# A change to a kernel

A Trainium2 kernel in raw Bass. Each change is traced through the code before it is run; then its result is given, and at the end why.

## The kernel

This version passes the check below. Parts that the changes do not touch are left out, as marked.

~~~python
import math
import numpy as np
import concourse.bass as bass
from concourse import mybir
from contextlib import ExitStack
def vit_tower_kernel(nc, x_t, gamma_t, tok_pack, aug_pack, up_pack, wide_pack, b2_rows, rpb_rev, out):
    fp32 = mybir.dt.float32
    bf16 = mybir.dt.bfloat16
    ALU = mybir.AluOpType
    ACT = mybir.ActivationFunctionType
    AX = mybir.AxisListType.X
    P = 128
    D, N_ALL = x_t.shape
    T = gamma_t.shape[0]
    B = N_ALL // T
    NT = T // P
    HALF = T // 2
    NH, RPB = rpb_rev.shape
    DH = D // NH
    G = B * NH
    PARTS = 3
    E = b2_rows.shape[0] // PARTS
    HID = wide_pack.shape[0]
    TERMS = 6
    ROWS = TERMS * DH
    UPPER = P // 2
    MAXROWS = ROWS + PARTS
    RING = 4
    VC = 32
    FW = 2 * P
# ... lines 31 to 37 stand in the diff
    UNITS = B * E
    TILES = (slice(0, (B - 1) * NT), slice((B - 1) * NT, B * NT))
    ds = bass.ds
    qk_scratch = nc.dram_tensor("qk_parts", [2, G, DH, TERMS, T], bf16).ap()
    v_scratch = nc.dram_tensor("v_padded", [G, P, NT * VC], fp32).ap()
    o_scratch = nc.dram_tensor("outputs", [G, VC, T], fp32).ap()
    r_scratch = nc.dram_tensor("inverse_sums", [G, T], fp32).ap()
# ... lines 45 to 48 left out
    with ctx:
        def sb(name, shape, dt):
            return ctx.enter_context(nc.sbuf_tensor(name, shape, dt))
        def sem(name):
# ... lines 53 to 66 stand in the diff
        w2_s = wide_w[:, 0:E * D].rearrange("p (e d) -> p e d", e=E)
        bo_b = wide_w[:, E * D:E * D + D]
        alpha = wide_w[:, E * D + D:E * D + D + 1]
        proj_s = wide_w[:, E * D + D + 1:E * D + 2 * D + 1]
        proj_b, gam_c, bet_c = (wide_w[:, E * D + 2 * D + i:E * D + 2 * D + i + 1] for i in (1, 2, 3))
        br_b = wide_w[:, E * D + 2 * D + 4:E * D + 2 * D + 4 + E]
        b1_s = wide_w[:, E * D + 2 * D + 4 + E:E * D + 2 * D + 4 + 2 * E]
# ... lines 74 to 81 stand in the diff
        rpb_s = sb("rpb_s", [NH, RPB], fp32)
        f_diff = sb("f_diff", [NH, FW], fp32)
        f_rest = sb("f_rest", [NH, FW], fp32)
        f_p = sb("f_p", [NH, PARTS, FW], bf16)
        ident = sb("ident", [P, P], fp32)
# ... lines 87 to 93 left out
        inv_d2 = sb("inv_d2", [P, NT], fp32)
        eps2_s = sb("eps2_s", [P, NT], fp32)
# ... lines 96 to 105 stand in the diff
        h_all = sb("h_all", [P, B * NT, D], fp32)
        xc = sb("xc", [P, 2, NT, D], fp32)
        sq = sb("sq", [P, NT, D], fp32)
        hn = sb("hn", [P, 2, NT, D], fp32)
        mean = sb("mean", [P, 2, NT], fp32)
        nmean = sb("nmean", [P, 2, NT], fp32)
        var = sb("var", [P, 2, NT], fp32)
# ... lines 113 to 120 stand in the diff
        qk_l = sb("qk_l", [P, T], bf16)
        v_pad = sb("v_pad", [P, NH, NT, VC], fp32)
        q_ring = sb("q_ring", [P, RING, T], bf16)
# ... lines 124 to 129 left out
        SQ = VC
        max_p = sb("max_p", [P, 2, SQ], bf16)
# ... lines 132 to 161 left out
        ps = ctx.enter_context(nc.psum_tensor("ps", [P, 8, 512], fp32))
        tok_w_loaded = sem("tok_w_loaded")
        wide_loaded = sem("wide_loaded")
        small_loaded = sem("small_loaded")
        aug_loaded = sem("aug_loaded")
        x_loaded = [sem(f"x_loaded{b}") for b in range(B)]
        gamma_loaded = [sem(f"gamma_loaded{i}") for i in range(NT // 2)]
        pool_seq = sem("pool_seq")
        dve_seq = sem("dve_seq")
        act_seq = sem("act_seq")
# ... lines 172 to 179 stand in the diff
        b2_ready = sem("b2_ready")
# ... lines 181 to 191 stand in the diff
        tok_summed = sem("tok_summed")
        ret_copied = sem("ret_copied")
        y_turned = sem("y_turned")
        y_read = sem("y_read")
        h_ready = sem("h_ready")
# ... lines 197 to 201 left out
        hn_ready = sem("hn_ready")
        hn_turned = sem("hn_turned")
# ... lines 204 to 211 stand in the diff
        qk_l_ready = sem("qk_l_ready")
        v_pad_ready = sem("v_pad_ready")
        qk_stored = [sem(f"qk_stored{i}") for i in range(PARTS)]
        v_stored = sem("v_stored")
        operands = [sem(f"operands{u}") for u in range(RING)]
# ... lines 217 to 234 left out
        diag_ready = sem("diag_ready")
        bias_spread = sem("bias_spread")
        bias_kept = sem("bias_kept")
# ... lines 238 to 263 left out
        y_seq = sem("y_seq")
        out_stored = [sem(f"out_stored{i}") for i in range(2)]
        N_OPERANDS = 5
# ... lines 267 to 270 left out
        Q_TERMS = (slice(0, 3), slice(3, 6, 2), slice(4, 5))
        K_TERMS = (slice(2, 5), slice(0, 6, 5), slice(1, 2))
        def proj_bank(b):
# ... lines 274 to 301 stand in the diff
            for b in range(B):
                sp.dma_start(f_scratch[NH * b:NH * b + NH, :, :], f_p[:, :, :]).then_inc(f_stored, 16)
            def load_operands(g, u):
                for j in range(2):
                    rows = slice(UPPER * j, UPPER * j + ROWS)
                    for qk, ring in ((1, k_ring), (0, q_ring)):
                        sp.dma_start(ring[rows, u, :],
                                     qk_scratch[qk, ds(g, 1), :, :, :].rearrange("o d i t -> (o d i) t")
                                     ).then_inc(operands[u], 16)
                f_g = f_scratch[ds(g, 1), :, :]
                sp.dma_start(x_ring[:, u, :, :],
                             bass.AP(tensor=f_g.tensor, offset=f_g.offset, ap=[[1, P], [FW, PARTS], [1, P]])
                             ).then_inc(operands[u], 16)
# ... lines 315 to 413 left out
            for b in range(B):
                halves = 2 if b == B - 1 else 1
                rows = NT // halves
                for i in range(halves):
                    sp.wait_ge(out_ready, b + 1 + i)
                    cols = slice(NT // 2 // halves * i, NT // 2 // halves * (i + 1))
                    for j in range(2):
                        first = NT * b + NT // 2 * j
# ... lines 422 to 427 left out
        def _(pool):
# ... lines 429 to 438 left out
            ones_where(ident[:, :], 0, [[-1, P]], 1).then_inc(ident_ready, 1)
            for m, value in ((f_diff[:, :], 0.0), (b2_p[:, :, :, :], 0.0),
                             (k_ring[UPPER // 2:UPPER, :, :], 1.0), (k_ring[UPPER + UPPER // 2:P, :, :], 1.0)):
# ... lines 442 to 448 stand in the diff
            pool.wait_ge(pads_ready, 1)
# ... lines 450 to 456 left out
            gp.memset(ones_done[:, :], 0.0).then_inc(consts_ready, 1)
            pool.wait_ge(wide_loaded, 16)
            pool.wait_ge(ident_ready, 1)
            gp.tensor_scalar(proj_diag[:, :], ident[0:D, 0:D], proj_b[0:D, :], None, ALU.mult).then_inc(diag_ready, 1)
            pool.wait_ge(tables_ready, 1)
            def power(n):
                par = n % 2
                over, add = (inv_d, eps_s) if n < B else (inv_d2, eps2_s)
                pool.wait_ge(var_ready, n + 1)
                gp.tensor_tensor(varm[:, par, :], var[:, par, :], over[:, :], ALU.mult).then_inc(vare_ready, 1)
                pool.wait_ge(vare_ready, n * 2 + 1)
                gp.tensor_tensor(vare[:, par, :], varm[:, par, :], add[:, :], ALU.add).then_inc(vare_ready, 1)
# ... lines 469 to 501 left out
            def square_late(b):
# ... lines 503 to 505 left out
                gp.tensor_tensor(sq[:, :, :], xc[:, n % 2, :, :], xc[:, n % 2, :, :], ALU.mult).then_inc(sq_ready, 1)
# ... lines 507 to 521 left out
        def _(act):
            A = nc.scalar
            def square(n):
                act.wait_ge(xc_ready, n + 1)
                act.wait_ge(var_ready, n)
# ... lines 527 to 594 stand in the diff
                act.wait_ge(o_stored[v % 2], it * 32 + 16 * (-1, 0, 0, 1)[u] + 1)
                A.activation(o_t[:, v % 2, :], ps[:, PVB, 0:2 * P], ACT.Copy).then_inc(o_copied[v], 1)
            def attend_act(it, first, last):
# ... lines 598 to 636 left out
            def weights_copy(b):
                act.wait_ge(w_turned, 2)
                A.activation(wt[:, b, :], ps[:, 7, :].bitcast(bf16)[:, 0:HALF], ACT.Copy).then_inc(w_t_copied, 1)
# ... lines 640 to 651 left out
        def _(dve):
            V = nc.vector
            def chain(counter, base):
                count = [0]
                def step(ins):
                    count[0] += 1
                    ins.then_inc(counter, 1)
# ... lines 659 to 677 stand in the diff
                step(V.tensor_scalar(f_diff[:, P:P + RPB], rpb_s[:, :], rpb_s[:, 0:1], None, ALU.subtract))
                step(V.tensor_copy(f_p[:, 0, :], f_diff[:, :]))
                step(V.tensor_tensor(f_rest[:, :], f_diff[:, :], f_p[:, 0, :], ALU.subtract))
                step(V.tensor_copy(f_p[:, 1, :], f_rest[:, :]))
                V.tensor_tensor(f_p[:, 2, :], f_rest[:, :], f_p[:, 1, :], ALU.subtract).then_inc(f_ready, 1)
                for j in range(2):
                    rows = slice(UPPER * j, UPPER * j + PARTS * E)
# ... lines 685 to 688 left out
                    V.tensor_tensor(p2, b2_rest[rows, :], p1, ALU.subtract).then_inc(b2_ready, 1)
            def over_d(m):
                return m.rearrange("p (m o) -> p m o", o=1).to_broadcast([P, NT, D])
            def norm_center(src, n):
                par = n % 2
                step = chain(norm_seq, 2 * n)
                step(V.tensor_reduce(mean[:, par, :], src, AX, ALU.add))
                step(V.tensor_scalar(nmean[:, par, :], mean[:, par, :], -1.0 / D, None, ALU.mult))
                V.tensor_tensor(xc[:, par, :, :], src, over_d(nmean[:, par, :]), ALU.add).then_inc(xc_ready, 1)
            def norm_var(n):
                dve.wait_ge(sq_ready, n + 1)
                V.tensor_reduce(var[:, n % 2, :], sq[:, :, :], AX, ALU.add).then_inc(var_ready, 1)
# ... lines 701 to 714 stand in the diff
                bank = S1A + 2 * (s % 2)
                V.tensor_reduce(nmax[:, par, s:s + 1], ps[:, bank:bank + 2, :].rearrange("p a n -> p (a n)"),
                                AX, ALU.max, negate=True).then_inc(s1_reduced[s % 2], 1)
            def turn_maxima(n, par, sent):
                dve.wait_ge(max_split, n + 1)
                if sent is not None:
# ... lines 721 to 780 stand in the diff
            def add_residual(b):
                h_b = h_all[:, NT * b:NT * (b + 1), :]
                dve.wait_ge(proj_done, b + 1)
                dve.wait_ge(h_biased, b + 1)
                V.tensor_tensor(h_b, h_b, ps[:, proj_bank(b), :].rearrange("p (m d) -> p m d", d=D),
                                ALU.add).then_inc(res_seq, 1)
# ... lines 787 to 791 left out
            def scale(b):
                norm_scale(B + b)
            def norm_affine(b):
                dve.wait_ge(xn_turned, b + 1)
                V.tensor_scalar(xf[:, b, :], ps[:, 1, :], gam_c, bet_c, ALU.mult, ALU.add).then_inc(xf_ready, 1)
# ... lines 797 to 902 left out
            for k in range(UNITS):
# ... lines 904 to 907 left out
                V.tensor_tensor(hid_w[:, k % 2, :], hid[:, k % 2, :],
                                ps[:, 4:6, :].rearrange("p a n -> p (a n)"), ALU.mult).then_inc(hid_scaled, 1)
# ... lines 910 to 916 left out
        def _(pe):
            mm = nc.tensor.matmul
            def turn_four(dst_bank, src, done):
                for c in range(NT // 2):
                    last = nc.tensor.transpose(ps[:, dst_bank, P * c:P * (c + 1)], src[:, P * c:P * (c + 1)],
                                               ident[:, :])
                last.then_inc(done, 1)
            def turn(src, bank, done):
                for m in range(NT):
                    c = m % (NT // 2)
                    last = nc.tensor.transpose(ps[0:D, bank + m // (NT // 2), P * c:P * (c + 1)], src(m), ident[:, :])
                last.then_inc(done, 1)
# ... lines 929 to 984 stand in the diff
                return mm(ps[:, bank + j, :], q_ring[rows, u, P * s:P * (s + 1)],
                          k_ring[rows, u, HALF * j:HALF * (j + 1)], start=True, stop=(s > 0 or j == 0))
            def scores_upper(g, s, u):
                pe.wait_ge(s1_reduced[s % 2], g * (NT // 2) + s // 2)
                scores_by_query(g, s, u, 1)
            def scores_lower(g, s, u):
                bank = S1A + 2 * (s % 2)
                last = scores_by_query(g, s, u, 0)
                if s == 0:
                    for i in range(PARTS):
                        last = mm(ps[:, bank + 1, HALF - P:HALF], flip_b[:, :], x_ring[:, u, i, :],
                                  start=False, stop=(i == PARTS - 1))
# ... lines 997 to 1062 stand in the diff
                corner = s == NT - 1 and j == 0
                rows = slice(UPPER * j, UPPER * j + MAXROWS)
# ... lines 1065 to 1266 left out
    def twice(w):
        return np.concatenate([w.reshape(w.shape[0], -1)] * 2, axis=0)
# ... lines 1269 to 1292 left out
        args.append(nc.dram_tensor(name, v.shape, mybir.dt.from_np(v.dtype), kind="ExternalInput").ap())
# ... lines 1294 to 1297 left out
~~~

## The check

Each version is built for the chip and then run in the instruction-level simulator with its race detector on. The run must end, and the outputs must be finite and agree with the reference within bounds. A version can fail by a data race, a semaphore race, a deadlock, NaN or inf, wrong values, a read of memory that it has not written, or a refusal by the build. The simulator fills memory that was never written with NaN and refuses most reads of bytes that still belong to an earlier tile.

## Change 1, to the kernel above

~~~diff
--- before.py
+++ after.py
@@ -31,7 +31,6 @@
     CH = 512
     NCH = N_ALL // CH
     WARM = (5, 2, 2)
-    KX = 96
     EPS = 1e-5
     SCALE = float(DH) ** -0.5
     LOWEST = -3.0e38
@@ -53,14 +52,18 @@
             return ctx.enter_context(nc.semaphore(name))
         gamma_sb = sb("gamma_sb", [P, NT, T], fp32)
         x_rows = sb("x_rows", [P, N_ALL], fp32)
-        x_all = x_rows[0:KX, :]
-        tok_w = sb("tok_w", [D, tok_pack.shape[1]], fp32)
+        tok_w = sb("tok_w", [P, tok_pack.shape[1]], fp32)
         A = D + 1
-        wq_t, wk_t, wv_t = (tok_w[:, A * i:A * (i + 1)] for i in range(3))
-        wo_s = tok_w[:, 3 * A:3 * A + D]
-        aug_w = sb("aug_w", [D + 1, aug_pack.shape[1]], fp32)
-        qk_w = aug_w[:, 0:2 * D]
-        vv_w = aug_w[:, 2 * D:3 * D]
+        wq_t, wk_t, wv_t = (tok_w[:, A * i:A * i + D] for i in range(3))
+        bq_c, bk_c, bv_c = (tok_w[:, A * i + D:A * (i + 1)] for i in range(3))
+        wo_s = tok_w[0:D, 3 * A:3 * A + D]
+        w_fold = sb("w_fold", [P, P + 3 * D], fp32)
+        wk_d, wq_d, wvo, vo_b = (w_fold[:, a:z] for a, z in ((0, P), (P, P + D), (P + D, P + 2 * D), (P + 2 * D, P + 3 * D)))
+        bv_b = sb("bv_b", [D, P], fp32)
+        qkv_w = sb("qkv_w", [P, 3 * D], fp32)
+        qkv_b = sb("qkv_b", [1, 3 * D], fp32)
+        qk_bias = sb("qk_bias", [P, 1], fp32)
+        av_b = sb("av_b", [D, P], fp32)
         UPS = E * HID
         up_w = sb("up_w", [P, UPS + VC], fp32)
         wide_w = sb("wide_w", [P, wide_pack.shape[1]], fp32)
@@ -74,8 +77,6 @@
         proj_diag = sb("proj_diag", [D, D], fp32)
         ones_f = sb("ones_f", [D, P], fp32)
         proj_bb = sb("proj_bb", [P, D], fp32)
-        wqk = sb("wqk", [KX, KX], fp32)
-        wvo = sb("wvo", [KX, D], fp32)
         b2_r = sb("b2_r", [P, D], fp32)
         b2_rest = sb("b2_rest", [P, D], fp32)
         b2_p = sb("b2_p", [P, PARTS, 2, D], bf16)
@@ -96,10 +97,10 @@
         zeros = sb("zeros", [P, NT], fp32)
         half_pow = sb("half_pow", [P, NT], fp32)
         qk_scale = sb("qk_scale", [P, 1], fp32)
-        g_t = sb("g_t", [KX, 2, T], fp32)
-        vt_s = sb("vt_s", [P, HALF], fp32)
+        k_t = sb("k_t", [P, 2, T], fp32)
+        q_t = sb("q_t", [P, 2, HALF], fp32)
         v_s = sb("v_s", [P, 2, NT, D], fp32)
-        gated = sb("gated", [P, 4, HALF], fp32)
+        gated = sb("gated", [P, 2, T], fp32)
         ret_t = sb("ret_t", [P, HALF], fp32)
         y_s = sb("y_s", [P, NT, D], fp32)
         neg_s = sb("neg_s", [P, NT, D], fp32)
@@ -113,8 +114,7 @@
         varm = sb("varm", [P, 2, NT], fp32)
         vare = sb("vare", [P, 2, NT], fp32)
         rstd = sb("rstd", [P, 2, NT], fp32)
-        vv_t = sb("vv_t", [P, HALF], fp32)
-        hn_t = sb("hn_t", [D + 1, T], fp32)
+        hn_t = sb("hn_t", [P, HALF], fp32)
         qk_h = sb("qk_h", [P, T], bf16)
         qk_rest = sb("qk_rest", [P, T], fp32)
         qk_m = sb("qk_m", [P, T], bf16)
@@ -172,8 +172,7 @@
         consts_ready = sem("consts_ready")
         ident_ready = sem("ident_ready")
         warm_ready = sem("warm_ready")
-        x_ones = sem("x_ones")
-        w_cleared = sem("w_cleared")
+        bv_spread = sem("bv_spread")
         tables_ready = sem("tables_ready")
         pads_ready = sem("pads_ready")
         f_ready = sem("f_ready")
@@ -181,11 +180,11 @@
         f_stored = sem("f_stored")
         folded = sem("folded")
         folded_copied = sem("folded_copied")
-        g_projected = sem("g_projected")
-        g_copied = sem("g_copied")
-        vt_projected = sem("vt_projected")
-        vt_copied = sem("vt_copied")
-        v_turned = sem("v_turned")
+        k_projected = sem("k_projected")
+        k_copied = sem("k_copied")
+        q_projected = sem("q_projected")
+        q_copied = sem("q_copied")
+        v_projected = sem("v_projected")
         v_copied = sem("v_copied")
         tok_scored = sem("tok_scored")
         tok_gated = sem("tok_gated")
@@ -204,8 +203,9 @@
         hn_t_copied = sem("hn_t_copied")
         qk_done = sem("qk_done")
         vv_done = sem("vv_done")
-        vv_copied = sem("vv_copied")
-        vv_turned = sem("vv_turned")
+        qk_scaled = sem("qk_scaled")
+        bias_turned = sem("bias_turned")
+        bias_copied = sem("bias_copied")
         qk_h_ready = sem("qk_h_ready")
         qk_r_ready = sem("qk_r_ready")
         qk_m_ready = sem("qk_m_ready")
@@ -274,28 +274,31 @@
             return 2 if b < B - 1 else 7
         def up_bank(k):
             return 0 if k % 2 else 2
-        FIRST_SCORES = {0: 1, 3: 2, 5: 1, 7: 1, 9: 1, 11: 1, 13: 2, 15: 7}
-        FIRST_MAXIMA = {0: 1, 5: 1, 8: 2, 10: 4, 14: 1, 15: 7}
         block = ctx.enter_context(nc.Block())
         @block.sync
         def _(sp):
-            sp.dma_start(tok_w[:, :], tok_pack).then_inc(tok_w_loaded, 16)
-            sp.dma_start(x_all[0:D, 0:T], x_t[:, 0:T]).then_inc(x_loaded[0], 16)
+            def twice(of):
+                return of.rearrange("(o p) n -> o p n", o=1).to_broadcast([2, D, of.shape[1]])
+            def load_x(b):
+                sp.dma_start(x_rows[:, T * b:T * (b + 1)], twice(x_t[:, T * b:T * (b + 1)])).then_inc(x_loaded[b], 16)
+            sp.dma_start(tok_w[:, :], twice(tok_pack)).then_inc(tok_w_loaded, 16)
+            load_x(0)
             gamma_v = gamma_t.rearrange("(s p) t -> p s t", p=P)
             sp.dma_start(gamma_sb[:, 0:2, :], gamma_v[:, 0:2, :]).then_inc(gamma_loaded[0], 16)
             sp.dma_start(wide_w[:, :], wide_pack).then_inc(wide_loaded, 16)
             sp.dma_start(gamma_sb[:, 2:4, :], gamma_v[:, 2:4, :]).then_inc(gamma_loaded[1], 16)
-            sp.dma_start(x_all[0:D, T:2 * T], x_t[:, T:2 * T]).then_inc(x_loaded[1], 16)
+            load_x(1)
             for i in range(2, NT // 2):
                 sp.dma_start(gamma_sb[:, 2 * i:2 * i + 2, :], gamma_v[:, 2 * i:2 * i + 2, :]
                              ).then_inc(gamma_loaded[i], 16)
-            sp.dma_start(aug_w[:, :], aug_pack).then_inc(aug_loaded, 16)
+            sp.dma_start(qkv_w[:, :], twice(aug_pack[0:D, :])).then_inc(aug_loaded, 16)
+            sp.dma_start(qkv_b[:, :], aug_pack[D:D + 1, :]).then_inc(aug_loaded, 16)
             sp.dma_start(up_w[:, 0:UPS + E], up_pack).then_inc(up_loaded, 16)
             sp.dma_start(rpb_s[:, :], rpb_rev).then_inc(small_loaded, 16)
             for j in range(2):
                 sp.dma_start(b2_r[UPPER * j:UPPER * j + PARTS * E, :], b2_rows).then_inc(small_loaded, 16)
             for b in range(2, B):
-                sp.dma_start(x_all[0:D, T * b:T * (b + 1)], x_t[:, T * b:T * (b + 1)]).then_inc(x_loaded[b], 16)
+                load_x(b)
             for counter in (*exp_done, *pv_done, *o_copied, *max_turned, *o_stored):
                 sp.sem_inc(counter, 1)
             sp.wait_ge(f_ready, 1)
@@ -442,7 +445,7 @@
                 after(gp.memset(m, value))
             after(gp.memset(v_pad[:, :, :, :], 0.0))
             after(gp.memset(v_pad[:, :, :, DH:DH + 1], 1.0))
-            for m, value in ((hn_t[D:D + 1, :], 1.0), (ones_f[:, :], 1.0), (max_p[:, :, :], 0.0), (up_w[:, UPS + E:], 0.0),
+            for m, value in ((ones_f[:, :], 1.0), (max_p[:, :, :], 0.0), (up_w[:, UPS + E:], 0.0),
                              (w_p[:, :, :, :, :], 0.0), (e_base[:, :], math.e)):
                 after(gp.memset(m, value))
             gp.memset(flip_b[:, :], 0.0).then_inc(pads_ready, 1)
@@ -527,68 +530,72 @@
                 A.activation(sq[:, :, :], xc[:, n % 2, :, :], ACT.Square).then_inc(sq_ready, 1)
             def flat(a, b, rows=P):
                 return ps[0:rows, a:b, :].rearrange("p a n -> p (a n)")
-            def leave_g(b):
-                act.wait_ge(g_projected, b + 1)
+            def leave_k(b):
+                act.wait_ge(k_projected, b + 1)
                 if b >= 2:
-                    act.wait_ge(tok_scored, (b - 1) * 2 * NT)
-                A.activation(g_t[:, b % 2, :], flat(4, 6, KX), ACT.Copy).then_inc(g_copied, 1)
-                act.wait_ge(vt_projected, b + 1)
-                act.wait_ge(v_turned, b)
-                A.activation(vt_s[:, :], ps[:, 6, :], ACT.Copy).then_inc(vt_copied, 1)
-            def leave_v(b):
-                act.wait_ge(v_turned, b + 1)
+                    act.wait_ge(tok_scored, (b - 1) * NT)
+                A.activation(k_t[:, b % 2, :], flat(5, 7), ACT.Identity, bias=bk_c).then_inc(k_copied, 1)
+            def leave_q(b):
+                act.wait_ge(q_projected, b + 1)
                 if b >= 2:
-                    act.wait_ge(tok_summed, (b - 1) * 2 * NT)
-                A.activation(v_s[:, b % 2, :, :].rearrange("p (j c) d -> p c j d", j=2),
-                             ps[:, 7, :].rearrange("p (c j d) -> p c j d", j=2, d=D),
-                             ACT.Copy).then_inc(v_copied, 1)
+                    act.wait_ge(tok_scored, (b - 1) * NT)
+                A.activation(q_t[:, b % 2, :], ps[:, 7, :], ACT.Identity, bias=bq_c).then_inc(q_copied, 1)
+            def leave_ret(n):
+                act.wait_ge(tok_summed, (n + 1) * NT)
+                act.wait_ge(y_turned, n)
+                A.activation(ret_t[:, :], ps[:, 4, :], ACT.Copy).then_inc(ret_copied, 1)
+            def leave_hn(n):
+                act.wait_ge(hn_turned, n + 1)
+                act.wait_ge(vv_done, n)
+                A.activation(hn_t[:, :], ps[:, 7, :], ACT.Copy).then_inc(hn_t_copied, 1)
+            def high_part(n):
+                act.wait_ge(qk_done, n + 1)
+                act.wait_ge(bias_copied, 2)
+                act.wait_ge(qk_stored[0], n * 2 * 16)
+                A.activation(qk_h[:, :], flat(5, 7), ACT.Identity, bias=qk_bias[:, 0:1]).then_inc(qk_h_ready, 1)
+            def middle_part(n):
+                act.wait_ge(qk_r_ready, n + 1)
+                act.wait_ge(qk_stored[1], n * 2 * 16)
+                A.activation(qk_m[:, :], qk_rest[:, :], ACT.Copy).then_inc(qk_m_ready, 1)
+            def leave_vv(n):
+                act.wait_ge(vv_done, n + 1)
+                act.wait_ge(v_stored, n * 16)
+                for j in range(2):
+                    last = A.activation(
+                        v_pad[:, :, NT // 2 * j:NT // 2 * (j + 1), 0:DH].rearrange("p h m c -> p m h c"),
+                        ps[:, 5 + j, 0:HALF // 2].rearrange("p (m h c) -> p m h c", h=NH, c=DH), ACT.Copy)
+                last.then_inc(v_pad_ready, 1)
             act.wait_ge(folded, 1)
-            act.wait_ge(w_cleared, 1)
-            A.activation(wqk[0:D + 1, 0:D + 1], ps[0:D + 1, 3, 0:D + 1], ACT.Copy).then_inc(folded_copied, 1)
-            A.activation(wvo[0:D + 1, :], ps[0:D + 1, 3, P:P + D], ACT.Copy).then_inc(folded_copied, 1)
-            leave_g(0)
-            leave_v(0)
-            for b in range(B + 1):
-                for u in range(2 * NT):
-                    n = b - 1
-                    if u == 0 and b > 0:
-                        act.wait_ge(tok_summed, b * 2 * NT)
-                        act.wait_ge(y_turned, n)
-                        A.activation(ret_t[:, :], ps[:, 3, :], ACT.Copy).then_inc(ret_copied, 1)
-                    if u == 4 and b + 1 < B:
-                        leave_g(b + 1)
-                    if u == 6 and b > 0:
-                        square(n)
-                    if u == 8 and b + 1 < B:
-                        leave_v(b + 1)
-                    if u == 10 and b > 0:
-                        act.wait_ge(hn_turned, b)
-                        act.wait_ge(pads_ready, 1)
-                        act.wait_ge(vv_done, n)
-                        A.activation(hn_t[0:D, :], flat(4, 6, D), ACT.Copy).then_inc(hn_t_copied, 1)
-                    if u == 12 and b > 0:
-                        act.wait_ge(qk_done, b)
-                        act.wait_ge(tables_ready, 1)
-                        act.wait_ge(qk_stored[0], n * 2 * 16)
-                        A.activation(qk_h[:, :], flat(6, 8), ACT.Identity,
-                                     scale=qk_scale[:, 0:1]).then_inc(qk_h_ready, 1)
-                        act.wait_ge(vv_done, b)
-                        A.activation(vv_t[:, :], ps[:, 4, :], ACT.Copy).then_inc(vv_copied, 1)
-                    if u == 13 and b > 0:
-                        act.wait_ge(qk_r_ready, b)
-                        act.wait_ge(qk_stored[1], n * 2 * 16)
-                        A.activation(qk_m[:, :], qk_rest[:, :], ACT.Copy).then_inc(qk_m_ready, 1)
-                    if u == 14 and b == 0:
-                        act.wait_ge(bias_spread, 1)
-                        A.activation(proj_bb[:, :], ps[:, 6, 0:D], ACT.Copy).then_inc(bias_kept, 1)
-                    if u == 14 and b > 0:
-                        act.wait_ge(vv_turned, b)
-                        act.wait_ge(v_stored, n * 16)
-                        for j in range(2):
-                            last = A.activation(
-                                v_pad[:, :, NT // 2 * j:NT // 2 * (j + 1), 0:DH].rearrange("p h m c -> p m h c"),
-                                ps[:, 5, :].rearrange("p (m j h c) -> p j m h c", j=2, h=NH, c=DH)[:, j], ACT.Copy)
-                        last.then_inc(v_pad_ready, 1)
+            A.activation(w_fold[:, :], ps[:, 3, 0:P + 3 * D], ACT.Copy).then_inc(folded_copied, 1)
+            leave_k(0)
+            leave_q(0)
+            for b in range(B):
+                if b >= 1:
+                    leave_ret(b - 1)
+                if b >= 2:
+                    leave_hn(b - 2)
+                    high_part(b - 2)
+                    middle_part(b - 2)
+                    leave_vv(b - 2)
+                if b + 1 < B:
+                    leave_k(b + 1)
+                    leave_q(b + 1)
+                if b == 0:
+                    act.wait_ge(bias_turned, 1)
+                    act.wait_ge(tables_ready, 1)
+                    A.activation(qk_bias[:, :], ps[:, 7, 0:1], ACT.Identity, scale=qk_scale[:, 0:1]).then_inc(bias_copied, 1)
+                    A.activation(av_b[:, :], ps[0:D, 7, P:2 * P], ACT.Copy).then_inc(bias_copied, 1)
+                    act.wait_ge(bias_spread, 1)
+                    A.activation(proj_bb[:, :], ps[:, 7, 2 * P:2 * P + D], ACT.Copy).then_inc(bias_kept, 1)
+                if b >= 1:
+                    square(b - 1)
+            leave_ret(B - 1)
+            square(B - 1)
+            for n in (B - 2, B - 1):
+                leave_hn(n)
+                high_part(n)
+                middle_part(n)
+                leave_vv(n)
             def output_copy(it, g, u):
                 v = (u - 1) % RING
                 act.wait_ge(pv_done[3], g * (NT // 4) + 1)
@@ -659,19 +666,18 @@
                     dve.wait_ge(counter, base + count[0])
                 return step
             V.memset(sq[:, :, :], 0.0).then_inc(warm_ready, 1)
-            V.memset(wqk[:, :], 0.0)
-            V.memset(wvo[:, :], 0.0).then_inc(w_cleared, 1)
-            V.memset(x_all[D:KX, 0:T], 1.0).then_inc(x_ones, 1)
+            dve.wait_ge(tok_w_loaded, 16)
+            V.tensor_copy(bv_b[:, :], bv_c[0:D, :].to_broadcast([D, P])).then_inc(bv_spread, 1)
             for m, value in ((half_pow, -0.5), (inv_d, 1.0 / D), (eps_s, EPS), (inv_d2, (1.0 + EPS) / D),
                              (eps2_s, EPS * EPS), (zeros, 0.0)):
                 V.memset(m[:, :], value)
             V.memset(qk_scale[0:D, :], SCALE)
             V.memset(qk_scale[D:P, :], 1.0).then_inc(tables_ready, 1)
-            for b in range(1, B):
-                V.memset(x_all[D:KX, T * b:T * (b + 1)], 1.0).then_inc(x_ones, 1)
             for e in range(E):
                 V.memset(rank[:, :, e:e + 1], float(E - e))
             def small_tables():
+                dve.wait_ge(aug_loaded, 2 * 16)
+                V.tensor_scalar(qkv_w[:, 0:D], qkv_w[:, 0:D], SCALE, None, ALU.mult).then_inc(qk_scaled, 1)
                 dve.wait_ge(small_loaded, 3 * 16)
                 dve.wait_ge(pads_ready, 1)
                 step = chain(dve_seq, 0)
@@ -701,14 +707,10 @@
             def norm_scale(n):
                 dve.wait_ge(rstd_ready, n + 1)
                 dve.wait_ge(xc_ready, n + 1)
-                if n >= B:
-                    V.tensor_tensor(hn[:, n % 2, :, :].rearrange("p (c j) d -> p j c d", j=2),
-                                    xc[:, n % 2, :, :].rearrange("p (j c) d -> p j c d", j=2),
-                                    rstd[:, n % 2, :].rearrange("p (j c o) -> p j c o", j=2, o=1
-                                                                ).to_broadcast([P, 2, NT // 2, D]),
-                                    ALU.mult).then_inc(hn_ready, 1)
-                    return
-                V.tensor_tensor(hn[:, n % 2, :, :], xc[:, n % 2, :, :], over_d(rstd[:, n % 2, :]),
+                V.tensor_tensor(hn[:, n % 2, :, :].rearrange("p (c j) d -> p j c d", j=2),
+                                xc[:, n % 2, :, :].rearrange("p (j c) d -> p j c d", j=2),
+                                rstd[:, n % 2, :].rearrange("p (j c o) -> p j c o", j=2, o=1
+                                                            ).to_broadcast([P, 2, NT // 2, D]),
                                 ALU.mult).then_inc(hn_ready, 1)
             def row_max(g, s, par):
                 dve.wait_ge(s1_ready, g * NT + (s + 1))
@@ -721,60 +723,92 @@
                     for j in range(2):
                         dve.wait_ge(max_rows[sent[0]][j], sent[1])
                 V.transpose(max_t[:, par, :], max_p[:, par, :]).then_inc(max_turned[par], 1)
-            first = 0
-            for b in range(B + 1):
-                n = b - 1
-                for u in range(2 * NT):
-                    if b < B:
-                        s, j, at = u // 2, u % 2, b * 2 * NT + u
-                        if b == 0:
-                            dve.wait_ge(gamma_loaded[s // 2], 16)
-                        dve.wait_ge(tok_scored, at + 1)
-                        if at >= 4:
-                            dve.wait_ge(tok_summed, at - 3)
-                        V.tensor_tensor(gated[:, at % 4, :], ps[:, at % 3, :],
-                                        gamma_sb[:, s, HALF * j:HALF * (j + 1)], ALU.mult).then_inc(tok_gated, 1)
-                    if u == 12 and b == 0:
+            def gate(b, s):
+                at = b * NT + s
+                if b == 0 and s % 2 == 0:
+                    dve.wait_ge(gamma_loaded[s // 2], 16)
+                dve.wait_ge(tok_scored, at + 1)
+                if at >= 2:
+                    dve.wait_ge(tok_summed, at - 1)
+                V.tensor_tensor(gated[:, s % 2, :], ps[:, 2 * (s % 2):2 * (s % 2) + 2, :].rearrange("p a n -> p (a n)"),
+                                gamma_sb[:, s, :], ALU.mult).then_inc(tok_gated, 1)
+            def leave_v(b):
+                dve.wait_ge(v_projected, b + 1)
+                if b == 0:
+                    dve.wait_ge(folded_copied, 1)
+                if b >= 2:
+                    dve.wait_ge(tok_summed, (b - 1) * NT)
+                V.tensor_tensor(v_s[:, b % 2, :, :].rearrange("p (j c) d -> p j c d", j=2),
+                                ps[:, 5:7, 0:HALF // 2].rearrange("p j (c d) -> p j c d", d=D),
+                                vo_b.rearrange("p (a c d) -> p a c d", a=1, c=1).to_broadcast([P, 2, NT // 2, D]),
+                                ALU.add).then_inc(v_copied, 1)
+            def activate(n):
+                h_n = h_all[:, NT * n:NT * (n + 1), :]
+                dve.wait_ge(y_turned, n + 1)
+                if n == 0:
+                    dve.wait_ge(wide_loaded, 16)
+                bo_m = bo_b.rearrange("p (a b d) -> p a b d", a=1, b=1).to_broadcast([P, NT // 2, 2, D])
+                V.tensor_tensor(y_s[:, :, :].rearrange("p (j c) d -> p c j d", j=2),
+                                ps[:, 7, :].rearrange("p (c j d) -> p c j d", j=2, d=D), bo_m,
+                                ALU.add).then_inc(y_read, 1)
+                dve.wait_ge(y_read, n + 1)
+                V.tensor_scalar(neg_s[:, :, :], y_s[:, :, :], 0.0, alpha, ALU.min, ALU.mult).then_inc(y_seq, 1)
+                dve.wait_ge(y_seq, n + 1)
+                V.scalar_tensor_tensor(out=h_n, in0=y_s[:, :, :], scalar=0.0, in1=neg_s[:, :, :],
+                                       op0=ALU.max, op1=ALU.add).then_inc(h_ready, 1)
+            def first_center(n):
+                dve.wait_ge(h_ready, n + 1)
+                norm_center(h_all[:, NT * n:NT * (n + 1), :], n)
+            def rest_part(n):
+                dve.wait_ge(qk_h_ready, n + 1)
+                dve.wait_ge(qk_m_ready, n)
+                V.scalar_tensor_tensor(out=qk_rest[:, :], in0=ps[:, 5:7, :].rearrange("p a n -> p (a n)"),
+                                       scalar=qk_bias[:, 0:1], in1=qk_h[:, :], op0=ALU.add,
+                                       op1=ALU.subtract).then_inc(qk_r_ready, 1)
+            def low_part(n):
+                dve.wait_ge(qk_r_ready, n + 1)
+                dve.wait_ge(qk_m_ready, n + 1)
+                dve.wait_ge(qk_stored[2], n * 2 * 16)
+                V.tensor_tensor(qk_l[:, :], qk_rest[:, :], qk_m[:, :], ALU.subtract).then_inc(qk_l_ready, 1)
+            leave_v(0)
+            for b in range(B):
+                for s in range(NT):
+                    gate(b, s)
+                    if b == 0 and s == 5:
                         small_tables()
-                    for k in range(FIRST_MAXIMA.get(u, 0) if b == B else 0):
-                        row_max(first // NT, first % NT, first // NT)
-                        first += 1
-                    if u == 14 and b == B:
-                        turn_maxima(0, 0, None)
-                    if b == 0:
-                        continue
-                    h_n = h_all[:, NT * n:NT * (n + 1), :]
-                    if u == 3:
-                        dve.wait_ge(y_turned, b)
-                        if n == 0:
-                            dve.wait_ge(wide_loaded, 16)
-                        bo_m = bo_b.rearrange("p (a b d) -> p a b d", a=1, b=1).to_broadcast([P, NT // 2, 2, D])
-                        V.tensor_tensor(y_s[:, :, :].rearrange("p (j c) d -> p c j d", j=2),
-                                        ps[:, 7, :].rearrange("p (c j d) -> p c j d", j=2, d=D), bo_m,
-                                        ALU.add).then_inc(y_read, 1)
-                        dve.wait_ge(y_read, b)
-                        V.tensor_scalar(neg_s[:, :, :], y_s[:, :, :], 0.0, alpha, ALU.min, ALU.mult).then_inc(y_seq, 1)
-                    if u == 4:
-                        dve.wait_ge(y_seq, b)
-                        V.scalar_tensor_tensor(out=h_n, in0=y_s[:, :, :], scalar=0.0, in1=neg_s[:, :, :],
-                                               op0=ALU.max, op1=ALU.add).then_inc(h_ready, 1)
-                        dve.wait_ge(h_ready, b)
-                        norm_center(h_n, n)
-                    if u == 7:
-                        norm_var(n)
-                    if u == 9:
-                        norm_scale(n)
-                    if u == 13:
-                        dve.wait_ge(qk_h_ready, b)
-                        dve.wait_ge(qk_m_ready, n)
-                        V.scalar_tensor_tensor(out=qk_rest[:, :], in0=ps[:, 6:8, :].rearrange("p a n -> p (a n)"),
-                                               scalar=qk_scale[:, 0:1], in1=qk_h[:, :], op0=ALU.mult,
-                                               op1=ALU.subtract).then_inc(qk_r_ready, 1)
-                    if u == 14:
-                        dve.wait_ge(qk_r_ready, b)
-                        dve.wait_ge(qk_m_ready, b)
-                        dve.wait_ge(qk_stored[2], n * 2 * 16)
-                        V.tensor_tensor(qk_l[:, :], qk_rest[:, :], qk_m[:, :], ALU.subtract).then_inc(qk_l_ready, 1)
+                    if b >= 2 and s == 2:
+                        rest_part(b - 2)
+                    if b >= 2 and s == 3:
+                        low_part(b - 2)
+                    if b >= 1 and s == 4:
+                        activate(b - 1)
+                    if b >= 1 and s == 5:
+                        first_center(b - 1)
+                    if b >= 1 and s == 6:
+                        norm_var(b - 1)
+                    if b + 1 < B and s == NT - 1:
+                        leave_v(b + 1)
+                    if b >= 1 and s == NT - 1:
+                        norm_scale(b - 1)
+            def first_maxima(a, z):
+                for i in range(a, z):
+                    row_max(i // NT, i % NT, i // NT)
+            activate(B - 1)
+            first_center(B - 1)
+            first_maxima(0, 1)
+            rest_part(B - 2)
+            first_maxima(1, 2)
+            norm_var(B - 1)
+            low_part(B - 2)
+            first_maxima(2, 3)
+            norm_scale(B - 1)
+            first_maxima(3, 5)
+            rest_part(B - 1)
+            first_maxima(5, 7)
+            low_part(B - 1)
+            first_maxima(7, 8)
+            turn_maxima(0, 0, None)
+            first_maxima(8, 2 * NT)
             def invert_sums(b):
                 dve.wait_ge(sums_loaded[b // (B - 1)], 16 * (1 if b == B - 1 else B - 1))
                 V.reciprocal(inverse[:, b, :], sums[:, b, :]).then_inc(sums_inverted, 1)
@@ -929,56 +963,116 @@
             def warm(times):
                 zero = sq[:, :, :].rearrange("p m d -> p (m d)")
                 for _ in range(times):
-                    mm(ps[:, 7, 0:P], zero[:, 0:P], zero[:, 0:P], start=True, stop=True)
+                    mm(ps[:, 2, 0:P], zero[:, 0:P], zero[:, 0:P], start=True, stop=True)
             pe.wait_ge(warm_ready, 1)
             warm(WARM[0])
             pe.wait_ge(tok_w_loaded, 16)
-            mm(ps[0:D + 1, 3, 0:D + 1], wq_t, wk_t, start=True, stop=True)
-            mm(ps[0:D + 1, 3, P:P + D], wv_t, wo_s, start=True, stop=True).then_inc(folded, 1)
-            def project(b):
+            pe.wait_ge(ident_ready, 1)
+            pe.wait_ge(bv_spread, 1)
+            for j in range(2):
+                to = ps[D * j:D * (j + 1), 3, :]
+                mm(to[:, 0:P], wk_t, ident[:, :], start=True, stop=True)
+                mm(to[:, P:P + D], wq_t, ident[:, 0:D], start=True, stop=True)
+                mm(to[:, P + D:P + 2 * D], wv_t[0:D, :], wo_s, start=True, stop=True)
+            mm(ps[:, 3, P + 2 * D:P + 3 * D], bv_b[:, :], wo_s, start=True, stop=True).then_inc(folded, 1)
+            def x_half(b, j):
+                return x_rows[D * j:D * (j + 1), T * b + HALF * j:T * b + HALF * (j + 1)]
+            def project_k(b):
                 pe.wait_ge(x_loaded[b], 16)
-                pe.wait_ge(x_ones, b + 1)
                 if b >= 2:
-                    pe.wait_ge(bias_kept, 1)
                     pe.wait_ge(v_pad_ready, b - 2)
-                    pe.wait_ge(qk_r_ready, b - 2)
-                for j in range(2):
-                    last = mm(ps[0:KX, 4 + j, :], wqk[:, :], x_all[:, T * b + HALF * j:T * b + HALF * (j + 1)],
-                              start=True, stop=True)
-                last.then_inc(g_projected, 1)
-                for j in range(2):
-                    last = mm(ps[D * j:D * (j + 1), 6, :], wvo[:, :], x_all[:, T * b + HALF * j:T * b + HALF * (j + 1)],
-                              start=True, stop=True)
-                last.then_inc(vt_projected, 1)
-            def turn_v(b):
-                pe.wait_ge(vt_copied, b + 1)
+                if b >= 1:
+                    pe.wait_ge(v_copied, b)
+                for j in range(2):
+                    last = mm(ps[:, 5 + j, :], wk_d[D * j:D * (j + 1), :], x_half(b, j), start=True, stop=True)
+                last.then_inc(k_projected, 1)
+            def project_q(b):
                 if b >= 2:
                     pe.wait_ge(y_read, b - 1)
-                turn_four(7, vt_s, v_turned)
+                for j in range(2):
+                    last = mm(ps[D * j:D * (j + 1), 7, :], wq_d[D * j:D * (j + 1), :], x_half(b, j), start=True, stop=True)
+                last.then_inc(q_projected, 1)
+            def project_v(b):
+                pe.wait_ge(k_copied, b + 1)
+                for c in range(NT // 2):
+                    for j in range(2):
+                        last = mm(ps[:, 5 + j, D * c:D * (c + 1)], x_half(b, j)[:, P * c:P * (c + 1)],
+                                  wvo[D * j:D * (j + 1), :], start=True, stop=True)
+                last.then_inc(v_projected, 1)
             warm(WARM[1])
-            pe.wait_ge(folded_copied, 2)
-            project(0)
+            pe.wait_ge(folded_copied, 1)
+            project_k(0)
+            project_q(0)
             warm(WARM[2])
-            pe.wait_ge(ident_ready, 1)
-            turn_v(0)
+            project_v(0)
             def score(at):
-                b, u = at // (2 * NT), at % (2 * NT)
-                s, j = u // 2, u % 2
-                if u == 0:
-                    pe.wait_ge(g_copied, b + 1)
-                if at >= 3:
-                    pe.wait_ge(tok_gated, at - 2)
-                mm(ps[:, at % 3, :], x_all[:, T * b + P * s:T * b + P * (s + 1)],
-                   g_t[:, b % 2, HALF * j:HALF * (j + 1)], start=True, stop=True).then_inc(tok_scored, 1)
+                b, s = at // NT, at % NT
+                if s == 0:
+                    pe.wait_ge(k_copied, b + 1)
+                    pe.wait_ge(q_copied, b + 1)
+                if at >= 2:
+                    pe.wait_ge(tok_gated, at - 1)
+                for j in range(2):
+                    rows = slice(D * j, D * (j + 1))
+                    last = mm(ps[:, 2 * (s % 2) + j, :], k_t[rows, b % 2, P * s:P * (s + 1)], q_t[rows, b % 2, :],
+                              start=True, stop=True)
+                last.then_inc(tok_scored, 1)
             def retain(at):
-                b, u = at // (2 * NT), at % (2 * NT)
-                s, j = u // 2, u % 2
-                if u == 0:
+                b, s = at // NT, at % NT
+                if s == 0:
                     pe.wait_ge(v_copied, b + 1)
                     pe.wait_ge(ret_copied, b)
                 pe.wait_ge(tok_gated, at + 1)
-                mm(ps[D * j:D * (j + 1), 3, :], v_s[:, b % 2, s, :], gated[:, at % 4, :], start=(s == 0),
-                   stop=(s == NT - 1)).then_inc(tok_summed, 1)
+                for j in range(2):
+                    last = mm(ps[D * j:D * (j + 1), 4, :], v_s[:, b % 2, s, :], gated[:, s % 2, HALF * j:HALF * (j + 1)],
+                              start=(s == 0), stop=(s == NT - 1))
+                last.then_inc(tok_summed, 1)
+            def turn_y(n):
+                pe.wait_ge(ret_copied, n + 1)
+                if n == 0:
+                    pe.wait_ge(bias_kept, 1)
+                if n >= 2:
+                    pe.wait_ge(hn_t_copied, n - 1)
+                turn_four(7, ret_t, y_turned)
+            def turn_hn(n):
+                pe.wait_ge(hn_ready, n + 1)
+                pe.wait_ge(q_copied, min(n + 2, B - 1) + 1)
+                pe.wait_ge(y_read, min(n + 2, B))
+                for c in range(NT // 2):
+                    last = nc.tensor.transpose(ps[:, 7, P * c:P * (c + 1)],
+                                               hn[:, n % 2, 2 * c:2 * c + 2, :].rearrange("p m d -> p (m d)"),
+                                               ident[:, :])
+                last.then_inc(hn_turned, 1)
+            def project_qk(n):
+                if n == 0:
+                    pe.wait_ge(qk_scaled, 1)
+                pe.wait_ge(hn_t_copied, n + 1)
+                pe.wait_ge(v_copied, min(n + 3, B))
+                pe.wait_ge(v_pad_ready, n)
+                for j in range(2):
+                    rows = slice(D * j, D * (j + 1))
+                    last = mm(ps[:, 5 + j, :], qkv_w[rows, 0:2 * D], hn_t[rows, :], start=True, stop=True)
+                last.then_inc(qk_done, 1)
+            def project_vv(n):
+                pe.wait_ge(qk_r_ready, n + 1)
+                for c in range(NT // 2):
+                    for j in range(2):
+                        rows = slice(D * j, D * (j + 1))
+                        last = mm(ps[:, 5 + j, D * c:D * (c + 1)], hn_t[rows, P * c:P * (c + 1)], qkv_w[rows, 2 * D:3 * D],
+                                  start=True, stop=True)
+                last.then_inc(vv_done, 1)
+            def turn_bias():
+                pe.wait_ge(aug_loaded, 2 * 16)
+                pe.wait_ge(pads_ready, 1)
+                pe.wait_ge(q_copied, 2)
+                mm(ps[:, 7, 0:1], qkv_b[:, 0:2 * D], ones_f[0:1, 0:1], start=True, stop=True)
+                mm(ps[0:D, 7, P:2 * P], qkv_b[:, 2 * D:3 * D], ones_f[0:1, :], start=True, stop=True
+                   ).then_inc(bias_turned, 1)
+            def spread_bias():
+                pe.wait_ge(bias_copied, 2)
+                pe.wait_ge(diag_ready, 1)
+                mm(ps[:, 7, 2 * P:2 * P + D], ones_f[:, :], proj_diag[:, :], start=True, stop=False)
+                mm(ps[:, 7, 2 * P:2 * P + D], av_b[:, :], proj_s[0:D, :], start=False, stop=True).then_inc(bias_spread, 1)
             def scores_by_query(g, s, u, j):
                 bank = S1A + 2 * (s % 2)
                 rows = slice(UPPER * j, UPPER * j + ROWS)
@@ -997,66 +1091,53 @@
                 last.then_inc(s1_ready, 1)
             for at in range(2):
                 score(at)
-            first = 0
-            for b in range(B + 1):
-                n = b - 1
-                for u in range(2 * NT):
-                    at = b * 2 * NT + u
-                    if u % 2 == 0:
-                        for k in range(2):
-                            if at + 2 + k < B * 2 * NT:
-                                score(at + 2 + k)
-                        for k in range(2):
-                            if b < B:
-                                retain(at + k)
-                    if u == 2 and b > 0:
-                        pe.wait_ge(ret_copied, b)
-                        pe.wait_ge(qk_r_ready, n)
-                        turn_four(7, ret_t, y_turned)
-                    if u == 4 and b + 1 < B:
-                        project(b + 1)
-                    if u == 8 and b + 1 < B:
-                        turn_v(b + 1)
-                    if u == 10 and b > 0:
-                        pe.wait_ge(hn_ready, b)
-                        if b + 1 < B:
-                            pe.wait_ge(g_copied, b + 2)
-                        pe.wait_ge(v_pad_ready, n)
-                        turn(lambda m: hn[:, n % 2, m, :], 4, hn_turned)
-                    if u == 12 and b > 0:
-                        if n == 0:
-                            pe.wait_ge(aug_loaded, 16)
-                        pe.wait_ge(hn_t_copied, b)
-                        pe.wait_ge(y_read, b)
-                        if b + 1 < B:
-                            pe.wait_ge(vt_copied, b + 2)
-                            pe.wait_ge(v_copied, b + 2)
-                        for j in range(2):
-                            last = mm(ps[:, 6 + j, :], qk_w, hn_t[:, HALF * j:HALF * (j + 1)], start=True, stop=True)
-                        last.then_inc(qk_done, 1)
-                        for j in range(2):
-                            last = mm(ps[D * j:D * (j + 1), 4, :], vv_w, hn_t[:, HALF * j:HALF * (j + 1)],
-                                      start=True, stop=True)
-                        last.then_inc(vv_done, 1)
-                    if u == 14 and b > 0:
-                        pe.wait_ge(vv_copied, b)
-                        turn_four(5, vv_t, vv_turned)
-                    for k in range(FIRST_SCORES.get(u, 0) if b == B else 0):
-                        if first == 0:
-                            pe.wait_ge(consts_ready, 1)
-                            pe.wait_ge(tok_gated, B * 2 * NT)
-                        if first == 1:
-                            pe.wait_ge(ret_copied, B)
-                        if first % NT == 0:
-                            pe.wait_ge(operands[first // NT], 16 * N_OPERANDS)
-                        scores_upper(first // NT, first % NT, first // NT)
-                        scores_lower(first // NT, first % NT, first // NT)
-                        first += 1
-                    if u == 12 and b == 0:
-                        pe.wait_ge(diag_ready, 1)
-                        pe.wait_ge(pads_ready, 1)
-                        pe.wait_ge(vt_copied, 2)
-                        mm(ps[:, 6, 0:D], ones_f[:, :], proj_diag[:, :], start=True, stop=True).then_inc(bias_spread, 1)
+            for b in range(B):
+                for s in range(NT):
+                    at = b * NT + s
+                    retain(at)
+                    if at + 2 < B * NT:
+                        score(at + 2)
+                    if b >= 2 and s == 0:
+                        turn_hn(b - 2)
+                    if b >= 2 and s == 1:
+                        project_qk(b - 2)
+                    if b >= 1 and s == 2:
+                        turn_y(b - 1)
+                    if b >= 2 and s == 3:
+                        project_vv(b - 2)
+                    if b + 1 < B and s == 4:
+                        project_k(b + 1)
+                    if b + 1 < B and s == 5:
+                        project_q(b + 1)
+                    if b + 1 < B and s == 6:
+                        project_v(b + 1)
+                    if b == 0 and s == 6:
+                        turn_bias()
+                    if b == 0 and s == 7:
+                        spread_bias()
+            def first_scores(a, z):
+                for i in range(a, z):
+                    if i == 0:
+                        pe.wait_ge(consts_ready, 1)
+                        pe.wait_ge(tok_gated, B * NT)
+                    if i % NT == 0:
+                        pe.wait_ge(operands[i // NT], 16 * N_OPERANDS)
+                    scores_upper(i // NT, i % NT, i // NT)
+                    scores_lower(i // NT, i % NT, i // NT)
+            turn_y(B - 1)
+            first_scores(0, 2)
+            turn_hn(B - 2)
+            first_scores(2, 3)
+            project_qk(B - 2)
+            first_scores(3, 4)
+            project_vv(B - 2)
+            first_scores(4, 6)
+            turn_hn(B - 1)
+            first_scores(6, 7)
+            project_qk(B - 1)
+            first_scores(7, 8)
+            project_vv(B - 1)
+            first_scores(8, 2 * NT)
             pe.wait_ge(qk_r_ready, B)
             pe.wait_ge(v_pad_ready, B)
             def scores_by_key(s, u, j):
~~~

### Trace

1. Inventory, in diff order.
- `KX` goes.
- `tok_w` becomes 128 rows. New buffers are `w_fold`, `bv_b`, `qkv_w`, `qkv_b`, `qk_bias`, `av_b`, `k_t` and `q_t`; `aug_w`, `wqk`, `wvo` (as a buffer), `g_t`, `vt_s` and `vv_t` go; `gated` becomes [P, 2, T] and `hn_t` becomes [P, HALF].
- Semaphores are renamed: `k_/q_/v_projected`, `k_/q_copied`, `qk_scaled`, `bias_turned`, `bias_copied`, `bv_spread`.
- SP loads x, the token pack and the qkv weights twice over the partitions; Pool drops the memset of the `hn_t` ones row.
- ACT: new per-batch order of `leave_ret`, `leave_hn`, `high_part`, `middle_part`, `leave_vv`, `leave_k`, `leave_q`, `square`.
- DVE: `gate`, `leave_v`, `activate`, `rest_part`, `low_part` at fixed steps s, then a tail.
- PE: folding in bank 3, scores in banks 0-3, sums in bank 4, k/v/qk/vv in 5-6, q/y/hn/bias in 7; the norm's transposes move to two batches later.

2. Sizes. `ps[:, 2, 0:P]`, `HALF` filling a 512-column bank and `HALF = T // 2` give T = 1024 and NT = 8. `ps[D * j:D * (j + 1), ...]` filling 128 partitions gives D = 64. B is not printed as a number. `for b in range(2, B)`, `TILES` that splits off the first B-1 batches, and the many `b >= 2` branches fit B above 2.

3. Is the folding right? `mm(to[:, 0:P], wk_t, ident)` contracts 128 rows of the doubled pack and gives the transposed key weights with columns repeated, on each partition half. `wq_d` takes 64 identity columns. `vo_b` is 128 equal rows of bv·wo. All 320 columns of bank 3 are written on 128 partitions before `folded`, so `w_fold` reads nothing unwritten. Several `start=True` writes in one bank clear bits only, as the Trainium skill's PSUM page states, and none of these groups accumulates across another. The values hold.

4. Do k, q and v meet? k for half j goes to bank 5+j on all partitions, q for half j to partitions 64j of bank 7. Scores for j use rows 64j of both, in bank 2(s%2)+j. Rows are keys, columns are queries, as gamma expects. `project_v` puts token block 4j+c at bank 5+j, column 64c, and `leave_v` reads "p j (c d)". They match.

5. Is the attention bias kept? Column 0 of bank 7 holds the qk bias, scaled by `qk_scale`, and the q weights are scaled in place by DVE. `high_part` and `rest_part` both add it. The v bias is passed through `proj_s` into `proj_bb`, valid where the attention weights sum to one. `proj_s` is covered by `diag_ready`, which Pool raises after `wide_loaded`. The two-matmul group in `spread_bias` has no other matmul between.

6. Score and gate rings at the first trips. `score(2)` waits `tok_gated` 1, freeing banks 0-1; `gate` at=2 waits `tok_summed` 1, freeing `gated[:, 0]`. PE issues `retain(at)` before `score(at + 2)`, so neither waits on the other. Bank 4 has two groups in disjoint quadrants, which the PSUM page treats as independent. No race here.

7. Batch 0 run through. `project_k(1)` at s=4 waits `v_copied` 1; `project_q(1)` at s=5 has no y wait since b=1; `score(8)` at s=6 waits `k_copied` 2 and `q_copied` 2, met by ACT's first loop trip. `turn_bias` follows, then `spread_bias`. DVE's `leave_v(1)` at s=7 waits `v_projected` 2, issued at s=6. Batch 0 finishes.

8. Batch 1 run through. `turn_y(0)` at s=2 waits `ret_copied` 1 and `bias_kept` 1, then raises `y_turned` to 1. DVE at s=4 runs `activate(0)`, whose `y_read` increment makes `y_read` = 1. `project_q(2)` at s=5 waits `pe.wait_ge(y_read, b - 1)`, that is 1: met. ACT copies k and q of batch 2 and then squares; DVE's `norm_var(0)` at s=6 is served. DVE ends with `leave_v(2)` and `norm_scale(0)`, so `hn_ready` = 1.

9. Batch 2, PE at s=0: `retain(16)` needs `v_copied` 3, `ret_copied` 2 and `tok_gated` 17. ACT's `leave_ret(1)` supplies the second, DVE the others. `score(18)` follows. Then `turn_hn(0)` with these waits: `hn_ready` 1, met; `q_copied` min(2, B-1)+1 = 3, met; and `pe.wait_ge(y_read, min(n + 2, B))`, which is 2 for B ≥ 3.

10. Who can bring `y_read` to 2? The printed increment is the first instruction of `activate`, once per batch, and its own following wait `dve.wait_ge(y_read, n + 1)` fits exactly one per batch. `activate(0)` gave 1. The second is `activate(1)`, placed in DVE's batch 2 at s=4 behind `dve.wait_ge(y_turned, n + 1)`, that is 2. `y_turned` is raised by `turn_y`, and `turn_y(1)` stands in PE's batch 2 at s=2. That lies behind `turn_hn(0)` at s=0 on the same queue.

11. Could some other increment close this? SP's initial `sem_inc` list is `exp_done`, `pv_done`, `o_copied`, `max_turned` and `o_stored`; `y_read` is absent. Could PE skip ahead? The Trainium skill's TensorE page says the queue pulls only weight loads ahead, and matmuls stay in program order; a sequencer wait blocks what follows it. So PE waits for `y_read` 2, which needs `turn_y(1)` from PE itself. The cycle is closed and depends on no timing.

12. Does it depend on B? With B = 2 the loop never reaches `b >= 2`; the tail runs `turn_y(1)` first, then `turn_hn(0)` with min(2, 2) = 2, which is satisfiable. In the tail for any B, `turn_hn(B - 2)` wants B after `turn_y(B - 1)`, also satisfiable. So the count fits the tail and is one too high inside the loop. The only escape is B = 2, against the evidence in step 2.

13. Remaining places. In the tail, `first_scores(0, 2)` waits `operands[0]` before batches B-2 and B-1 have their q and k, a batch earlier than before. SP's placement of those loads is in left-out lines, so this stays open. The DMA sources of shape [2, D, n] go into [128, n] destinations with equal element counts; the Trainium skill does not say whether the builder accepts this. `leave_vv` reads banks 5-6 after `vv_done`, with `project_vv` behind `qk_r_ready`: ordered.

14. Weighing: folding, layouts and bank hand-overs hold. The certain fault is PE waiting in `turn_hn(0)` of batch 2 for a `y_read` that only its own later `turn_y(1)` can cause. DVE then stops in `activate(1)` and ACT in `leave_hn(0)`, and no output is stored. The forecast is a deadlock, with B = 2 the small remaining doubt.

Verdict before the run: it deadlocks (chance of passing: 5 in 100).

### Result

The version deadlocked.

~~~text
DeadlockException: Deadlock detected!
simulate(): machine quiescent with 32 timeline(s) still parked — deadlock:
  core 0 I-1795: parked on SemWait { wait: SyncWait { sync_type: semaphore, id: 152, ant_name: Some("qk_h_ready"), wait_mode: sem_ge_imm, wait_value: Some(1), wait_reg: None }, receive_overhead_ns: 11 }
  core 0 I-2786: parked on SemWait { wait: SyncWait { sync_type: semaphore, id: 137, ant_name: Some("y_read"), wait_mode: sem_ge_imm, wait_value: Some(2), wait_reg: None }, receive_overhead_ns: 29 }
  core 0 I-585: parked on SemWait { wait: SyncWait { sync_type: semaphore, id: 141, ant_name: Some("var_ready"), wait_mode: sem_ge_imm, wait_value: Some(2), wait_reg: None }, receive_overhead_ns: 35 }
[cut]
~~~

## Trying a fix

Steps 9 and 10 found it: `y_read` at 2 is PE in `turn_hn(0)`. `qk_h_ready` at 1 is DVE in `rest_part(0)`, earlier than step 14's `activate(1)`; `var_ready` at 2 is likely Pool's `power(1)`. The loop must ask n + 1, the tail B. The message is cut.

~~~diff
--- before.py
+++ after.py
@@ -1038,5 +1038,5 @@
                 pe.wait_ge(hn_ready, n + 1)
                 pe.wait_ge(q_copied, min(n + 2, B - 1) + 1)
-                pe.wait_ge(y_read, min(n + 2, B))
+                pe.wait_ge(y_read, n + 1 if n < B - 2 else B)
                 for c in range(NT // 2):
                     last = nc.tensor.transpose(ps[:, 7, P * c:P * (c + 1)],
~~~

In the loop, `turn_hn(b - 2)` now needs only `activate(b - 2)`, which ran a batch earlier and read the last y in bank 7. The tail's two calls keep B, since `turn_y(B - 1)` precedes them. The later printed waits can all be met in order. The main risk is the left-out SP code: `first_scores(0, 2)` needs `operands[0]` before batch B-2 is stored. Values past batch 1 are also untested, so a pass is likely but not certain. Chance of passing: 80 in 100.

The patched version passed the check.

The pass confirms that the wait count was the fault and that the tail's operand loads, a guess at left-out SP code, can finish; the patched version was not run on a chip. The patch cures the fault and gives up nothing: `project_q` already waited for the loop's new count. "needs only `activate(b - 2)`" holds for `y_read` alone; `turn_hn` also waits for `hn_ready` and `q_copied`. In the loop, `turn_y`'s `hn_t_copied` count is one short, but `project_qk` ahead of it covers this.

## Why change 1 failed

The rule is that an in-order queue cannot pass a wait that is met only by its own later work; it comes from the code and the message. Before the change, `turn_four(7, ret_t, y_turned)` at u == 2 stood ahead of PE's `pe.wait_ge(y_read, b)` at u == 12, and the norm's transposes used banks 4 and 5, so they needed no `y_read` wait. The Trainium skill's page on hangs lists unsatisfiable semaphore waits as a cause, so a chip would likely hang too (not run).

The trace in hindsight. Steps 9 to 11 decided it. Step 14 is false in "DVE then stops in `activate(1)`": DVE stops earlier, at s == 2, in `rest_part(0)`. Step 10 thus named one of several loops. Another runs from `rest_part(0)` through ACT's `high_part(0)`, which stands behind `leave_hn(0)`, back to `turn_hn(0)`. A third runs through `gate(2, 3)`, which also stands ahead of `activate(1)` and needs `score(19)`, issued by PE after `turn_hn(0)`. ACT's stop in `leave_hn(0)` fits the code. Step 2's inference that B exceeds 2 is borne out by the parked waits. Step 13's doubt about the doubled DMA sources is settled for the build, since the version reached simulation. Its doubt about the tail's operand loads rested on left-out lines; the patched version, which keeps them, settles it for the simulator.

To carry over. When a software pipeline moves a stage before another on the same in-order queue, recount each cumulative wait at its new place, and check that no increment it needs lies behind it on that queue or, on another engine, behind a wait for work that this queue issues later.
